# Issue pacing of the expert row scatters on the Pool queue in the overlapped phase

A Trainium2 kernel in raw Bass, reviewed for correctness before it was run.

## The reference

~~~python
import numpy as np
import jax
import jax.numpy as jnp
def _softmax(x, axis=-1):
    return jax.nn.softmax(x, axis=axis)
def _gelu(x):
    return jax.nn.gelu(x, approximate=True)
def _silu(x):
    return jax.nn.silu(x)
def _sigmoid(x):
    return jax.nn.sigmoid(x)
def _layernorm(x, axis=-1, eps=1e-05):
    m = jnp.mean(x, axis=axis, keepdims=True)
    v = jnp.var(x, axis=axis, keepdims=True)
    return (x - m) / jnp.sqrt(v + eps)
def _scatter_add(tgt, idx, src, axis=0):
    return tgt.at[idx].add(src)
def _segment_sum(src, seg, n):
    return jax.ops.segment_sum(src, seg, n)
kernel_name = 'mk_conv_attn_hybrid_d2_conv_nchw512_r4_3dd836'
def setup_inputs(seed: int=0):
    np.random.seed(seed)
    _w = jnp.asarray
    def _rec_inputs():
        import jax
        import jax.numpy as jnp
        _gk = jax.random.key(seed)
        x = -0.0002928 + 1 * jax.random.normal(jax.random.fold_in(_gk, 1), (8, 128, 32, 32), jnp.float32)
        return x
    x = _rec_inputs()
    def _L0_conv_setup():
        import jax, jax.numpy as jnp
        import numpy as np
        import math
        B, C, H, W = (8, 128, 32, 32)
        NH = 8
        G = 32
        EPS = 1e-06
        def group_norm(x, gamma, beta, groups=G, eps=EPS):
            b, c, h, w = x.shape
            xr = x.reshape(b, groups, c // groups, h, w)
            mu = xr.mean(axis=(2, 3, 4), keepdims=True)
            var = xr.var(axis=(2, 3, 4), keepdims=True)
            xn = ((xr - mu) * jax.lax.rsqrt(var + eps)).reshape(b, c, h, w)
            return xn * gamma[None, :, None, None] + beta[None, :, None, None]
        def conv2d(x, w, b, pad):
            y = jax.lax.conv_general_dilated(x, w, window_strides=(1, 1), padding=[(pad, pad), (pad, pad)], dimension_numbers=('NCHW', 'OIHW', 'NCHW'))
            return y + b[None, :, None, None]
        key = jax.random.key(seed)
        ks = jax.random.split(key, 20)
        def n(k, shape, s=0.02):
            return jax.random.normal(k, shape, dtype=jnp.float32) * s
        f32 = jnp.float32
        return {'hidden_states': jax.random.normal(ks[0], (B, C, H, W), dtype=f32), 'pre_g': jnp.ones(C, f32), 'pre_b': jnp.zeros(C, f32), 'norm_g': jnp.ones(C, f32), 'norm_b': jnp.zeros(C, f32), 'post_g': jnp.ones(C, f32), 'post_b': jnp.zeros(C, f32), 'pos_emb': n(ks[1], (1, C, 32, 32)), 'wq': n(ks[2], (C, C)), 'wk': n(ks[3], (C, C)), 'wv': n(ks[4], (C, C)), 'wq0': n(ks[5], (C // 2, C)), 'wq1': n(ks[6], (C // 2, C)), 'wk0': n(ks[7], (C // 2, C)), 'wk1': n(ks[8], (C // 2, C)), 'wv0': n(ks[9], (C // 2, C)), 'wv1': n(ks[10], (C // 2, C)), 'sa_w1': n(ks[11], (C // 8, C, 1, 1)), 'sa_b1': jnp.zeros(C // 8, f32), 'sa_w2': n(ks[12], (C // 8, C // 8, 3, 3)), 'sa_b2': jnp.zeros(C // 8, f32), 'sa_w3': n(ks[13], (1, C // 8, 1, 1)), 'sa_b3': jnp.zeros(1, f32), 'ff_w1': n(ks[14], (C, 2 * C)), 'ff_b1': jnp.zeros(C, f32), 'ff_w2': n(ks[15], (C, C)), 'ff_b2': jnp.zeros(C, f32), 'out_w': n(ks[16], (C, C)), 'out_b': jnp.zeros(C, f32)}
    _L0_conv_all = _L0_conv_setup()
    _L0_conv_in = {k: v for k, v in _L0_conv_all.items() if k in ('pre_g', 'pre_b', 'norm_g', 'norm_b', 'post_g', 'post_b', 'pos_emb', 'wq', 'wk', 'wv', 'wq0', 'wq1', 'wk0', 'wk1', 'wv0', 'wv1', 'sa_w1', 'sa_b1', 'sa_w2', 'sa_b2', 'sa_w3', 'sa_b3', 'ff_w1', 'ff_b1', 'ff_w2', 'ff_b2', 'out_w', 'out_b')}
    del _L0_conv_all
    def _L1_attn_setup():
        import jax, jax.numpy as jnp
        import numpy as np
        NUM_HEADS = 8
        SCALE = 16 ** (-0.5)
        key = jax.random.key(seed)
        k1, k2 = jax.random.split(key)
        B, S, D = (4, 512, 128)
        x = jax.random.normal(k1, (B, S, D), dtype=jnp.float32)
        w_qkv = jax.random.normal(k2, (D, 3 * D), dtype=jnp.float32) * D ** (-0.5)
        return {'x': x, 'w_qkv': w_qkv}
    _L1_attn_all = _L1_attn_setup()
    _L1_attn_in = {k: v for k, v in _L1_attn_all.items() if k in ('w_qkv',)}
    del _L1_attn_all
    def _L1_ffn_setup():
        import jax, jax.numpy as jnp
        import numpy as np
        TOP_K = 2
        key = jax.random.key(seed)
        ks = jax.random.split(key, 4)
        B, S, D, H, E = (2, 1024, 128, 512, 8)
        scale_in = 1.0 / np.sqrt(D)
        scale_h = 1.0 / np.sqrt(H)
        return {'x': jax.random.normal(ks[0], (B, S, D), dtype=jnp.float32), 'gate_w': jax.random.normal(ks[1], (D, E), dtype=jnp.float32) * scale_in, 'gate_b': jnp.zeros((E,), dtype=jnp.float32), 'w1': jax.random.normal(ks[2], (E, D, H), dtype=jnp.float32) * scale_in, 'b1': jnp.zeros((E, H), dtype=jnp.float32), 'w2': jax.random.normal(ks[3], (E, H, D), dtype=jnp.float32) * scale_h, 'b2': jnp.zeros((E, D), dtype=jnp.float32)}
    _L1_ffn_all = _L1_ffn_setup()
    _L1_ffn_in = {k: v for k, v in _L1_ffn_all.items() if k in ('gate_w', 'gate_b', 'w1', 'b1', 'w2', 'b2')}
    del _L1_ffn_all
    return {'x': x, 'L0_conv_pre_g': _L0_conv_in['pre_g'], 'L0_conv_pre_b': _L0_conv_in['pre_b'], 'L0_conv_norm_g': _L0_conv_in['norm_g'], 'L0_conv_norm_b': _L0_conv_in['norm_b'], 'L0_conv_post_g': _L0_conv_in['post_g'], 'L0_conv_post_b': _L0_conv_in['post_b'], 'L0_conv_pos_emb': _L0_conv_in['pos_emb'], 'L0_conv_wq': _L0_conv_in['wq'], 'L0_conv_wk': _L0_conv_in['wk'], 'L0_conv_wv': _L0_conv_in['wv'], 'L0_conv_wq0': _L0_conv_in['wq0'], 'L0_conv_wq1': _L0_conv_in['wq1'], 'L0_conv_wk0': _L0_conv_in['wk0'], 'L0_conv_wk1': _L0_conv_in['wk1'], 'L0_conv_wv0': _L0_conv_in['wv0'], 'L0_conv_wv1': _L0_conv_in['wv1'], 'L0_conv_sa_w1': _L0_conv_in['sa_w1'], 'L0_conv_sa_b1': _L0_conv_in['sa_b1'], 'L0_conv_sa_w2': _L0_conv_in['sa_w2'], 'L0_conv_sa_b2': _L0_conv_in['sa_b2'], 'L0_conv_sa_w3': _L0_conv_in['sa_w3'], 'L0_conv_sa_b3': _L0_conv_in['sa_b3'], 'L0_conv_ff_w1': _L0_conv_in['ff_w1'], 'L0_conv_ff_b1': _L0_conv_in['ff_b1'], 'L0_conv_ff_w2': _L0_conv_in['ff_w2'], 'L0_conv_ff_b2': _L0_conv_in['ff_b2'], 'L0_conv_out_w': _L0_conv_in['out_w'], 'L0_conv_out_b': _L0_conv_in['out_b'], 'L1_attn_w_qkv': _L1_attn_in['w_qkv'], 'L1_ffn_gate_w': _L1_ffn_in['gate_w'], 'L1_ffn_gate_b': _L1_ffn_in['gate_b'], 'L1_ffn_w1': _L1_ffn_in['w1'], 'L1_ffn_b1': _L1_ffn_in['b1'], 'L1_ffn_w2': _L1_ffn_in['w2'], 'L1_ffn_b2': _L1_ffn_in['b2']}
def reference(x, L0_conv_pre_g, L0_conv_pre_b, L0_conv_norm_g, L0_conv_norm_b, L0_conv_post_g, L0_conv_post_b, L0_conv_pos_emb, L0_conv_wq, L0_conv_wk, L0_conv_wv, L0_conv_wq0, L0_conv_wq1, L0_conv_wk0, L0_conv_wk1, L0_conv_wv0, L0_conv_wv1, L0_conv_sa_w1, L0_conv_sa_b1, L0_conv_sa_w2, L0_conv_sa_b2, L0_conv_sa_w3, L0_conv_sa_b3, L0_conv_ff_w1, L0_conv_ff_b1, L0_conv_ff_w2, L0_conv_ff_b2, L0_conv_out_w, L0_conv_out_b, L1_attn_w_qkv, L1_ffn_gate_w, L1_ffn_gate_b, L1_ffn_w1, L1_ffn_b1, L1_ffn_w2, L1_ffn_b2):
    import jax
    import jax.numpy as jnp
    def _L0_conv_ref(hidden_states, pre_g, pre_b, norm_g, norm_b, post_g, post_b, pos_emb, wq, wk, wv, wq0, wq1, wk0, wk1, wv0, wv1, sa_w1, sa_b1, sa_w2, sa_b2, sa_w3, sa_b3, ff_w1, ff_b1, ff_w2, ff_b2, out_w, out_b):
        import jax, jax.numpy as jnp
        import numpy as np
        import math
        B, C, H, W = (8, 128, 32, 32)
        NH = 8
        G = 32
        EPS = 1e-06
        def group_norm(x, gamma, beta, groups=G, eps=EPS):
            b, c, h, w = x.shape
            xr = x.reshape(b, groups, c // groups, h, w)
            mu = xr.mean(axis=(2, 3, 4), keepdims=True)
            var = xr.var(axis=(2, 3, 4), keepdims=True)
            xn = ((xr - mu) * jax.lax.rsqrt(var + eps)).reshape(b, c, h, w)
            return xn * gamma[None, :, None, None] + beta[None, :, None, None]
        def conv2d(x, w, b, pad):
            y = jax.lax.conv_general_dilated(x, w, window_strides=(1, 1), padding=[(pad, pad), (pad, pad)], dimension_numbers=('NCHW', 'OIHW', 'NCHW'))
            return y + b[None, :, None, None]
        b, c, h, w = hidden_states.shape
        S = h * w
        residual = hidden_states
        x = group_norm(hidden_states, pre_g, pre_b)
        x = x + pos_emb
        s1 = jax.nn.silu(conv2d(x, sa_w1, sa_b1, 0))
        s2 = jax.nn.silu(conv2d(s1, sa_w2, sa_b2, 1))
        spatial_weights = jax.nn.sigmoid(conv2d(s2, sa_w3, sa_b3, 0))
        spatial_enhanced = x * spatial_weights
        sh = group_norm(x, norm_g, norm_b).reshape(b, c, S).transpose(0, 2, 1)
        enc = sh
        hd = c // NH
        def split_heads(t):
            return t.reshape(b, S, NH, hd).transpose(0, 2, 1, 3)
        qh = split_heads(sh @ wq.T)
        kh = split_heads(enc @ wk.T)
        vh = split_heads(enc @ wv.T)
        scores = jnp.einsum('bhqd,bhkd->bhqk', qh, kh) / math.sqrt(hd)
        probs = jax.nn.softmax(scores, axis=-1)
        standard_out = jnp.einsum('bhqk,bhkd->bhqd', probs, vh)
        standard_out = standard_out.transpose(0, 2, 1, 3).reshape(b, S, c)
        msh = spatial_enhanced.reshape(b, c, S).transpose(0, 2, 1)
        parts = []
        for wqm, wkm, wvm in ((wq0, wk0, wv0), (wq1, wk1, wv1)):
            qm = msh @ wqm.T
            km = enc @ wkm.T
            vm = enc @ wvm.T
            sc = jnp.einsum('bqd,bkd->bqk', qm, km) / math.sqrt(qm.shape[-1])
            parts.append(jnp.einsum('bqk,bkd->bqd', jax.nn.softmax(sc, axis=-1), vm))
        multi_out = jnp.concatenate(parts, axis=-1)
        combined = jnp.concatenate([standard_out, multi_out], axis=-1)
        fused = jax.nn.silu(combined @ ff_w1.T + ff_b1) @ ff_w2.T + ff_b2
        final = fused @ out_w.T + out_b
        final = final.transpose(0, 2, 1).reshape(b, c, h, w)
        final = group_norm(final, post_g, post_b)
        return final + residual
    def _L1_attn_ref(x, w_qkv):
        import jax, jax.numpy as jnp
        import numpy as np
        NUM_HEADS = 8
        SCALE = 16 ** (-0.5)
        B, S, D = x.shape
        H = NUM_HEADS
        Dh = D // H
        qkv = x @ w_qkv
        q, k, v = jnp.split(qkv, 3, axis=-1)
        def heads(t):
            return t.reshape(B, S, H, Dh).transpose(0, 2, 1, 3)
        q, k, v = (heads(q), heads(k), heads(v))
        dots = jnp.einsum('bhqd,bhkd->bhqk', q, k) * SCALE
        attn = jax.nn.softmax(dots, axis=-1)
        out = jnp.einsum('bhqk,bhkd->bhqd', attn, v)
        return out.transpose(0, 2, 1, 3).reshape(B, S, D)
    def _L1_ffn_ref(x, gate_w, gate_b, w1, b1, w2, b2):
        import jax, jax.numpy as jnp
        import numpy as np
        TOP_K = 2
        B, S, D = x.shape
        E = gate_w.shape[1]
        flat_x = x.reshape(-1, D)
        gate_logits = flat_x @ gate_w + gate_b
        raw_weights = jax.nn.softmax(gate_logits, axis=-1)
        top_w, top_idx = jax.lax.top_k(raw_weights, TOP_K)
        one_hot = jax.nn.one_hot(top_idx, E, dtype=flat_x.dtype)
        gate_output = (one_hot * top_w[..., None]).sum(axis=-2)
        h = jax.nn.gelu(jnp.einsum('td,edh->teh', flat_x, w1) + b1, approximate=False)
        expert_out = jnp.einsum('teh,ehd->ted', h, w2) + b2
        combined = jnp.einsum('ted,te->td', expert_out, gate_output)
        return combined.reshape(B, S, -1)
    def _gn(v, G=32, eps=1e-05):
        B_, C_, H_, W_ = v.shape
        g = v.reshape(B_, G, C_ // G, H_, W_)
        m = jnp.mean(g, axis=(2, 3, 4), keepdims=True)
        s = jnp.var(g, axis=(2, 3, 4), keepdims=True)
        return ((g - m) / jnp.sqrt(s + eps)).reshape(v.shape)
    def _ln_c(v, eps=1e-06):
        m = jnp.mean(v, axis=1, keepdims=True)
        s = jnp.var(v, axis=1, keepdims=True)
        return (v - m) / jnp.sqrt(s + eps)
    def _ln_t(v, eps=1e-05):
        m = jnp.mean(v, axis=-1, keepdims=True)
        s = jnp.var(v, axis=-1, keepdims=True)
        return (v - m) / jnp.sqrt(s + eps)
    def _to_tokens(v):
        B_, C_, H_, W_ = v.shape
        return v.reshape(B_, C_, H_ * W_).transpose(0, 2, 1)
    def _from_tokens(t, like):
        B_, C_, H_, W_ = like.shape
        return t.transpose(0, 2, 1).reshape(B_, C_, H_, W_)
    x = _L0_conv_ref(x, L0_conv_pre_g, L0_conv_pre_b, L0_conv_norm_g, L0_conv_norm_b, L0_conv_post_g, L0_conv_post_b, L0_conv_pos_emb, L0_conv_wq, L0_conv_wk, L0_conv_wv, L0_conv_wq0, L0_conv_wq1, L0_conv_wk0, L0_conv_wk1, L0_conv_wv0, L0_conv_wv1, L0_conv_sa_w1, L0_conv_sa_b1, L0_conv_sa_w2, L0_conv_sa_b2, L0_conv_sa_w3, L0_conv_sa_b3, L0_conv_ff_w1, L0_conv_ff_b1, L0_conv_ff_w2, L0_conv_ff_b2, L0_conv_out_w, L0_conv_out_b)
    t = _to_tokens(x)
    t = t + _L1_attn_ref(_ln_t(t), L1_attn_w_qkv)
    t = t + _L1_ffn_ref(_ln_t(t), L1_ffn_gate_w, L1_ffn_gate_b, L1_ffn_w1, L1_ffn_b1, L1_ffn_w2, L1_ffn_b2)
    x = _from_tokens(t, x)
    return x
_drawn_inputs = setup_inputs
def setup_inputs(seed=0):
    import zlib
    import numpy as np
    out = dict(_drawn_inputs(seed))
    spreads = {'L0_conv_pre_g': (1.0, 0.6),
     'L0_conv_pre_b': (0.0, 0.8),
     'L0_conv_norm_g': (1.0, 0.6),
     'L0_conv_norm_b': (0.0, 0.8),
     'L0_conv_post_g': (1.0, 0.2),
     'L0_conv_post_b': (0.0, 0.1),
     'L0_conv_sa_b1': (0.0, 0.8),
     'L0_conv_sa_b2': (0.0, 2.0),
     'L0_conv_ff_b1': (0.0, 0.459),
     'L0_conv_ff_b2': (0.0, 0.1),
     'L0_conv_out_b': (0.0, 0.1),
     'L1_ffn_gate_b': (0.0, 0.276),
     'L1_ffn_b1': (0.0, 0.509),
     'L1_ffn_b2': (0.0, 0.325)}
    factors = {'L0_conv_pos_emb': 8.0,
     'L0_conv_wq': 8.0,
     'L0_conv_wk': 8.0,
     'L0_conv_wv': 8.0,
     'L0_conv_wq0': 8.0,
     'L0_conv_wq1': 8.0,
     'L0_conv_wk0': 8.0,
     'L0_conv_wk1': 8.0,
     'L0_conv_wv0': 8.0,
     'L0_conv_wv1': 8.0,
     'L0_conv_sa_w1': 8.0,
     'L0_conv_sa_w2': 8.0,
     'L0_conv_sa_w3': 8.0,
     'L0_conv_ff_w1': 7.648}
    for name, (base, spread) in spreads.items():
        noise = np.random.default_rng([zlib.crc32(name.encode()), seed]).standard_normal(out[name].shape)
        drawn = base * np.exp(spread * noise) if base else spread * noise
        out[name] = jnp.asarray(drawn.astype(out[name].dtype))
    for name, factor in factors.items():
        out[name] = (out[name] * factor).astype(out[name].dtype)
    return out
~~~

## The kernel before

This version passed the check below.

Parts that the change does not touch are left out, as marked.

~~~python
from contextlib import ExitStack
import concourse.bass as bass
from concourse import mybir
F32 = mybir.dt.float32
BF16 = mybir.dt.bfloat16
U32 = mybir.dt.uint32
I32 = mybir.dt.int32
ACT = mybir.ActivationFunctionType
ALU = mybir.AluOpType
AX = mybir.AxisListType
P = 128
S = 1024
HALF = 512
NT = S // P
NH = 8
HD = P // NH
GH = 4
RUNS = (3, 2, 1)
PIECES = sum(RUNS)
ROWS = PIECES * HD
NE = 8
HID = 512
NC = HID // P
SIDE = 32
MULTI = 2
MD = 64
STEPS = 16
TILES = 2 * S // P + NE - 1
GROUP = 4
GROUPS = -(-TILES // GROUP)
WBUFS = 8
VW = HD + 1
ROUTES = 2 * NT
EPS_GN, EPS_LN = 1e-6, 1e-5
SC = 0
OB = 4
SM = 5
MX = 6
WEIGHTS = ["wk", "wq", "wv", "wkB", "wqB", "wvB", "ffa", "ffb", "ff2", "out",
           "wvm", "wkm0", "wkm1", "wqm0", "wqm1", "ident", "group", "ones"]
VECTORS = ["pre_g", "pre_b", "norm_g", "norm_b", "post_g", "post_b", "ff_b1", "ff_b2", "out_b",
           "sa_b1", "sa_b2", "sa_b3", "neg_half"]
HEAD_BLOCKS = NH * NT * 2
ALL_BLOCKS = HEAD_BLOCKS + MULTI * NT * 2
UNIT = HEAD_BLOCKS // 4
A_FRONT = 64
B_EARLY = 44
FAMILIES = {"a0": (0, 0, A_FRONT, 0), "a1": (0, A_FRONT, ALL_BLOCKS, 1), "b": (1, 0, HEAD_BLOCKS, 0)}
START_WINDOW = {0: ["pre"], 1: ["norm"]}
CONV_WINDOW = {0: ["turn_a1_1"], 1: ["tro0"], 2: ["tro1"], 3: ["tro2"], 4: ["tro3"], 8: ["tra0"], 9: ["trn0"],
# ... lines 51 to 53 left out
CONV_EXTRA = {5: ["stats_e"], 7: ["norm_e"], 15: ["routes"], 21: ["gates"], 30: ["biases"]}
PARTS_WINDOW = {2: ["tra3"], 4: ["tob0"], 6: ["tob1"], 12: ["tg0"], 14: ["tg1"]}
EXPERT_WINDOW = {1: ["ff1"], 2: ["ff2"], 3: ["outp"], 4: ["post"], 5: ["tg2"], 7: ["tr_x"], 8: ["tg3"], 10: ["tr_nb"],
                 11: ["kB"], 12: ["qB"], 13: ["vB"], 14: ["tg4"], 17: ["tg5"], 25: ["turn_b_0"]}
TOKEN_WINDOW = {1: ["pre"], 4: ["turn_b_1"], 5: ["norm"], 8: ["kA0"], 9: ["kA1"], 10: ["qA0"], 11: ["qA1"],
# ... lines 59 to 61 left out
FIRST_WINDOW = {0: ["kA0"], 1: ["kA1"], 2: ["qA0"], 3: ["qA1"], 4: ["c10"], 5: ["c11"], 6: ["vA0"], 7: ["vA1"],
                8: ["vm0"], 9: ["vm1"], 10: ["c2"], 13: ["c30"], 15: ["c31"], 16: ["turn_a0_0"]}
TOKEN_EXTRA = {0: ["start_pre"], 3: ["start_x1"], 7: ["start_xh"]}
CONV_BLOCKS = (4, 3, 3, 3, 3, 1, 3, 2, 4, 4, 2) + (4, 3, 4, 2, 3, 5, 5, 4, 2) + (4,) * 8 + (0,) * 4
TOKEN_BLOCKS = (5, 5, 5, 5) + (4,) * 8 + (5, 5, 5, 5, 4, 4, 4) + (5, 5, 5, 5, 6, 6) + (5, 5, 5, 6, 6, 5) + (0,)
HALVES = {"ff2": ("ff_act", "ff2_half"), "outp": ("ff2", "outp_half"), "tr_x": ("xr", "trx_half"),
          "tr_nb": ("ln_b", "trn_half"), "kB": ("xh_b", "kb_half"), "qB": ("xh_b", "qb_half")}
PAIR_SLOT = 14
SLOT_PAIRS = 2
TURN_PAIR = UNIT // 2
BETWEEN_PAIRS = {0: "tg4", 7: "tg5", TURN_PAIR: "turn_b_0"}
LAST_NORM = ("tro", "trn", "logits", "slots", "trg", "b2")
LAST_TILES = {0: ["tg0", "tg1"], 5: ["tg2"], 9: ["tg3"], 13: ["tg4"], 17: ["tg5"]}
LAST_RESULT = {0: ["res0", "res1"]}
SLOTS = TILES + 2
# ... lines 77 to 117 left out
def build(nc, x, pos, wts, vecs, sa1, sa2, sa3, w1, b1, w2, b2, gw, gb, iota, out):
    NB = x.shape[0]
    ctx = ExitStack()
    with ctx:
        def sb(name, shape, dt=F32):
            return ctx.enter_context(nc.sbuf_tensor(name, shape, dt))
        def sem(name):
            return ctx.enter_context(nc.semaphore(name))
        ps = ctx.enter_context(nc.psum_tensor("ps", [P, 8, HALF], F32))
# ... lines 127 to 232 left out
        parts_dram = nc.dram_tensor("parts_dram", (2, 2, P, 3, S), BF16, kind="Internal").ap()
        maxrow_dram = nc.dram_tensor("maxrow_dram", (2, 5, 3, 2 * NT, P), BF16, kind="Internal").ap()
        x_dram = nc.dram_tensor("x_dram", (TILES * P, P), F32, kind="Internal").ap()
        y_dram = nc.dram_tensor("y_dram", (TILES * P, P), F32, kind="Internal").ap()
# ... lines 237 to 251 left out
        hid_ready, gelu_done, y_ready, y_used = sem("hid_ready"), sem("gelu_done"), sem("y_ready"), sem("y_used")
        rows_scattered = sem("rows_scattered")
        rows_gathered = [sem("rows_gathered0"), sem("rows_gathered1")]
        rows_loaded, y_stored = ([sem(f"{n}{k}") for k in range(2)] for n in ("rows_loaded", "y_stored"))
# ... lines 256 to 316 left out
                dve.memset(one_b[:, :], 1.0).then_inc(consts_set, 1)
                dve.memset(ps[:, OB, :], 1.0).then_inc(consts_set, 1)
                dve.memset(sa2x[:, :, :], 0.0).then_inc(consts_set, 1)
                dve.wait_ge(weights_in, 16 * 14)
                dve.wait_ge(consts_set, 7)
                dve.tensor_copy(sa2x[:, :, 0:HD], sa2w[:, :, :]).then_inc(consts_set, 1)
                at_b2 = VECTORS.index("sa_b2")
                dve.tensor_scalar(half_2[:, :], vec2[:, at_b2:at_b2 + 1], 0.5, None, ALU.mult).then_inc(consts_set, 1)
                for i, name in enumerate(("ff_b1", "sa_b1", "sa_b2", "sa_b3")):
                    dve.tensor_scalar(half_b[:, i:i + 1], v(name), 0.5, None, ALU.mult).then_inc(consts_set, 1)
                dve.memset(both[:, :, :], 0.0).then_inc(consts_set, 1)
                dve.memset(run_a[:, :, :], 0.0).then_inc(consts_set, 1)
                dve.memset(run_b[:, :, :], 0.0).then_inc(consts_set, 1)
                dve.tensor_scalar(step_e[:, :, :], iow[:, :, :], float(P), None, ALU.mult).then_inc(consts_set, 1)
                dve.wait_ge(pool_set, 5)
                dve.tensor_scalar(below[:, :], int_a[:, 0:P], 0.0, -1.0, ALU.is_gt, ALU.add).then_inc(int_used, 1)
                dve.wait_ge(pool_set, 6)
                dve.tensor_scalar(tri_e[:, :, :].rearrange("p a b -> p (a b)"), int_a[:, 0:NE * NE], 0.0, float(P),
                                  ALU.is_gt, ALU.mult).then_inc(int_used, 1)
                dve.wait_ge(pool_set, 7)
                dve.tensor_copy(tile_at[:, :, :].rearrange("p a b -> p (a b)"), int_a[:, :]).then_inc(int_used, 1)
                dve.wait_ge(int_used, 3)
                stripes = ta[:, 0:P].rearrange("p (j c) -> p j c", c=2 * HD)
                dve.memset(stripes[:, :, 0:HD], 1.0).then_inc(consts_set, 1)
                dve.memset(stripes[:, :, HD:2 * HD], 0.0).then_inc(consts_set, 1)
                dve.wait_ge(consts_set, 19)
                dve.tensor_tensor(ta[:, P:2 * P], ta[:, 0:P], w("ident"), ALU.mult).then_inc(consts_set, 1)
                dve.wait_ge(consts_set, 20)
                dve.tensor_reduce(even[:, :], ta[:, P:2 * P], AX.X, ALU.add).then_inc(consts_set, 1)
                dve.tensor_copy(w("wkm0")[:, MD:P], w("wkm1")[:, MD:P]).then_inc(consts_set, 1)
                dve.tensor_copy(w("wqm0")[:, MD:P], w("wqm1")[:, MD:P]).then_inc(consts_set, 1)
                dve.wait_ge(consts_set, 23)
        def sync_program(sp, img, conv, experts, token, front, small):
            def spread_parts(a, i):
                sp.wait_ge(done[f"{'kq'[i]}3_{'ab'[a]}"], 2 if a == 0 else 1)
                sp.dma_start(parts_dram[a, i], parts[:, i, :, :]).then_inc(parts_out[a][i], 16)
            def spread_group(a, i, g):
                sp.wait_ge(parts_out[a][i], 16)
                for run, count in enumerate(RUNS):
                    first = sum(RUNS[0:run])
                    for j in range(count):
                        dst = (ks, qs)[i][HD * (first + j):HD * (first + j + 1), slot_of(a, g), :, :]
                        src = parts_dram[a, i, :, (j, run)[i], :].rearrange("(h two d) s -> two d h s", two=2, d=HD)
                        sp.dma_start(dst, src[g]).then_inc(spread[a][g], 16)
            def spread_max(f, u):
                a, _, _, first = FAMILIES[f]
                n = u - first + 1
                sp.wait_ge(rows_split[f], n)
                sp.dma_start(maxrow_dram[a, u].rearrange("r c s -> c r s"), maxrow[:, u % 2, :, :]).then_inc(rows_out[f], 16)
                sp.wait_ge(rows_out[f], 16 * n)
                if u < 4:
                    sp.dma_start(qs[ROWS:ROWS + 3, slot_of(a, u // 2), :, cols(u % 2)],
                                 maxrow_dram[a, u].rearrange("r (h t) s -> r h (t s)", h=GH)).then_inc(rows_in[f], 16)
                else:
                    for m in range(MULTI):
                        sp.dma_start(mrow[MD * m:MD * m + 3, :],
                                     maxrow_dram[a, u, :, m * NT:(m + 1) * NT, :].rearrange("r t s -> r (t s)")
                                     ).then_inc(rows_in[f], 16)
            def fetch(i):
                k = i % WBUFS
                if i == 3 and conv:
                    sp.wait_ge(blocks_used["a1"], ALL_BLOCKS - A_FRONT)
                elif i == 4 and conv:
                    sp.wait_ge(small_full, small["tra3"])
                elif 5 <= i < WBUFS and conv:
                    sp.wait_ge(mpv_done, STEPS)
                    sp.wait_ge(keys_added, 2 * (NT - 2))
                if i >= WBUFS:
                    sp.wait_ge(y_ready, i - WBUFS + 1)
                e = sp.value_load(tile_e[0:1, i:i + 1], min_val=0, max_val=NE - 1)
                for j, src in enumerate((w1, w2)):
                    sp.dma_start(expert_bufs[k][:, j, :], src[:, bass.ds(e, 1), :].rearrange("p a c -> p (a c)")
                                 ).then_inc(weights_ready[k], 16)
            def load_rows(g):
                if g >= 2:
                    sp.wait_ge(small_full, small[f"tg{g - 2}"])
                elif conv:
                    sp.wait_ge(pv_done[0], 2 * STEPS)
                n = min(GROUP, TILES - GROUP * g)
                sp.dma_start(rows_x[g % 2][:, 0:n * P].rearrange("p (t c) -> p t c", t=n),
                             x_dram[GROUP * P * g:(GROUP * g + n) * P, :].rearrange("(t p) c -> p t c", p=P)
                             ).then_inc(rows_loaded[g % 2], 16)
            def store_rows(g):
                sp.wait_ge(y_used, g + 1)
                n = min(GROUP, TILES - GROUP * g)
                sp.dma_start(y_dram[GROUP * P * g:(GROUP * g + n) * P, :].rearrange("(t p) c -> p t c", p=P),
                             rows_y[g % 2][:, 0:n * P].rearrange("p (t c) -> p t c", t=n)).then_inc(y_stored[g % 2], 16)
            def load_next():
                sp.wait_ge(done["xr"], 2)
                sp.dma_start(xin[:, :], x[bass.ds((img + 1) % NB, 1)].rearrange("a p s -> (a p) s")).then_inc(x_in, 16)
            if conv:
                spread_max("a1", 1)
                spread_max("a1", 2)
            if conv:
                spread_max("a1", 3)
                spread_max("a1", 4)
            if experts:
                sp.wait_ge(done["tile_e"], 1)
                for i in range(4):
                    fetch(i)
                sp.wait_ge(rows_scattered, 16 * ROUTES)
                load_rows(0)
                load_rows(1)
                for i in range(4, TILES):
                    fetch(i)
                    if i in (7, 8):
                        load_rows(i - 5)
                    if i in (12, 16, 20):
                        store_rows(i // GROUP - 3)
                    if i in (12, 16):
                        load_rows(4 + i // 16)
                    if i == 18 and token and front:
                        load_next()
            elif token:
                load_next()
            if token:
                sp.wait_ge(pv_done[0], 2 * STEPS)
                spread_parts(1, 0)
                spread_parts(1, 1)
                spread_group(1, 0, 0)
                spread_group(1, 1, 0)
            if experts:
                store_rows(GROUPS - 3)
                store_rows(GROUPS - 2)
            if token:
                spread_max("b", 0)
            if experts:
                store_rows(GROUPS - 1)
            if token:
                for i in range(2):
                    spread_group(1, i, 1)
                spread_max("b", 1)
            if token and not front:
                spread_max("b", 2)
                spread_max("b", 3)
            if front:
                spread_parts(0, 0)
                spread_group(0, 0, 0)
                spread_parts(0, 1)
                if token:
                    spread_max("b", 2)
                spread_group(0, 1, 0)
                if token:
                    spread_max("b", 3)
            if front:
                if token:
                    sp.wait_ge(pv_done[1], STEPS)
                for i in range(2):
                    spread_group(0, i, 1)
            if experts and token:
                sp.wait_ge(small_free, small["res1"])
                last = (img - 1 + NB) % NB
                sp.dma_start(out[bass.ds(last, 1)].rearrange("a p s -> (a p) s"), xe[:, :]).then_inc(out_done, 16)
            elif experts:
                for h in range(2):
                    sp.wait_ge(small_free, small[f"res{h}"])
                    sp.dma_start(out[NB - 1, :, cols(h)], xe[:, cols(h)]).then_inc(out_done, 16)
            if front:
                spread_max("a0", 0)
                sp.wait_ge(spread[0][0], 16 * 2 * PIECES)
                sp.wait_ge(spread[0][1], 16 * 2 * PIECES)
                sp.wait_ge(rows_in["a0"], 16)
            if experts:
                sp.wait_ge(out_done, 16 if token else 32)
        def pool_program(pool, conv, experts, token, front, small):
            def rstd(name, n):
                pool.wait_ge(done[name.replace("rstd", "var")], 1)
                pool.tensor_tensor(rs[:, 0:n], vn[:, 0:n], v("neg_half").to_broadcast([P, n]),
                                   ALU.pow).then_inc(done[name], 1)
            def gather_rows():
                pool.wait_ge(y_stored[0], 16 * ((GROUPS + 1) // 2))
                pool.wait_ge(y_stored[1], 16 * (GROUPS // 2))
                for h in range(2):
                    for k in range(2):
                        for t in range(4 * h, 4 * h + 4):
                            if token and front and (h, k, t) == (1, 1, 4):
                                rstd("pre_rstd", 1)
                            pool.indirect_dma_start(
                                out=routed[:, k, t, :], out_offset=None, in_=y_dram,
                                in_offset=bass.IndirectOffsetOnAxis(ap=slot_u[:, k, t:t + 1], axis=0)
                            ).then_inc(rows_gathered[h], 16)
            def combine_rows():
                pool.wait_ge(rows_gathered[0], 8 * ROUTES)
                pool.wait_ge(rows_gathered[1], 8 * ROUTES)
                pool.wait_ge(done["gate_k"], 1)
                for k in range(2):
                    pool.tensor_tensor(routed[:, k, :, :], routed[:, k, :, :],
                                       gate_k[:, k, :].unsqueeze(2).to_broadcast([P, NT, P]), ALU.mult
                                       ).then_inc(done["weighted"], 1)
                for k in range(2):
                    pool.wait_ge(done["weighted"], k + 1)
                    if k == 1:
                        pool.wait_ge(done["combined"], 1)
                    pool.tensor_tensor(toke[:, :, :], toke[:, :, :], routed[:, k, :, :], ALU.add
                                       ).then_inc(done["combined"], 1)
            if experts:
                rstd("ln_rstd_e", NT)
                pool.wait_ge(done["slots"], 1)
                for k in range(2):
                    for t in range(NT):
                        pool.indirect_dma_start(
                            out=x_dram, out_offset=bass.IndirectOffsetOnAxis(ap=slot_u[:, k, t:t + 1], axis=0),
                            in_=lnt[:, t, :], in_offset=None).then_inc(rows_scattered, 16)
                pool.wait_ge(rows_scattered, 16 * ROUTES)
            if experts and not token:
                gather_rows()
            if token:
                rstd("post_rstd", 1)
                rstd("ln_rstd_b", NT)
                if experts:
                    gather_rows()
                if experts and not front:
                    combine_rows()
            if front:
                if not (token and experts):
                    rstd("pre_rstd", 1)
                rstd("norm_rstd", 1)
                for i, x in enumerate("kq"):
                    for h in range(2):
                        pool.wait_ge(done[f"{x}2_a"], h + 1)
                        pool.tensor_tensor(parts[:, i, 2, cols(h)], rem[:, cols(h)], parts[:, i, 1, cols(h)],
                                           ALU.subtract).then_inc(done[f"{x}3_a"], 1)
                if token and experts:
                    combine_rows()
                for h in range(2):
                    pool.wait_ge(done["tanh1"], h + 1)
                    pool.wait_ge(small_free, small[f"c1{h}"])
                    for dx in range(3):
                        qd = slice(32 * dx, 32 * dx + 32)
                        lo, hi = max(0, 1 - dx), min(SIDE, SIDE + 1 - dx)
                        def shifted(ap):
                            return ap[qd, cols(h)].rearrange("p (y x) -> p y x", x=SIDE)[:, :, lo + dx - 1:hi + dx - 1]
                        dst = conv_in[qd, 1 + 16 * h:17 + 16 * h, lo:hi]
                        pool.tensor_tensor(dst, shifted(ta), shifted(tb), ALU.mult).then_inc(done["conv_in_dx"], 1)
                        pool.wait_ge(done["conv_in_dx"], 3 * h + dx + 1)
                        pool.tensor_tensor(dst, dst, shifted(tb), ALU.add).then_inc(done["conv_in"], 1)
                for h in range(2):
                    pool.wait_ge(small_free, small[f"c3{h}"])
                    pool.tensor_tensor(gated[:, cols(h)], ta[:, cols(h)], x1[:, cols(h)], ALU.mult
                                       ).then_inc(done["gated"], 1)
                    pool.wait_ge(done["gated"], 2 * h + 1)
                    pool.tensor_tensor(gated[:, cols(h)], gated[:, cols(h)], x1[:, cols(h)], ALU.add
                                       ).then_inc(done["gated"], 1)
                pool.wait_ge(done["gated"], 4)
            if experts:
                pool.wait_ge(done["combined"], 2)
                pool.dma_reset(range(rows_scattered.num, rows_gathered[1].num + 1))
        def tensor_program(pe, conv, experts, token, front, small):
            def start_small(name):
                if small[name] > 1:
                    pe.wait_ge(small_free, small[name] - 1)
            def max_block(f, j):
                a, first, _, _ = FAMILIES[f]
                u = unit_of(j)
                h, t, k = block_of(j)
                n = j - first
                if (f, j) == ("a0", 0):
                    pe.wait_ge(spread[0][0], 16 * 2 * PIECES)
                    if token:
                        pe.wait_ge(blocks_used["b"], HEAD_BLOCKS)
                if f == "b" and j == B_EARLY:
                    pe.wait_ge(spread[1][0], 16 * 2 * PIECES)
                if f == "b" and j == 2 * UNIT:
                    pe.wait_ge(spread[1][1], 16 * 2 * PIECES)
                if u == 4:
                    if h == 0:
                        multi_pair(j)
                    return
                if n >= 2:
                    pe.wait_ge(blocks_used[f], n - 1)
                slot, tile = slot_of(a, u // 2), u % 2 * NT // 2 + t
                pe.matmul(ps[:, MX + n % 2, :], qs[0:ROWS, slot, h, tile * P:(tile + 1) * P],
                          ks[0:ROWS, slot, h, cols(k)], start=True, stop=True).then_inc(blocks_ready[f], 1)
            def multi_pair(j):
                _, t, k = block_of(j)
                if j == HEAD_BLOCKS:
                    pe.wait_ge(small_free, small["km1"])
                    pe.wait_ge(small_free, small["qm1"])
                pe.wait_ge(blocks_used["a1"], j - A_FRONT)
                for m in range(MULTI):
                    rows = slice(MD * m, MD * (m + 1))
                    pe.matmul(ps[:, MX + m, :], qmh[rows, t * P:(t + 1) * P], kmh[rows, cols(k)],
                              start=True, stop=True).then_inc(blocks_ready["a1"], 1)
            def early_pair(d):
                j = 2 * d
                h, t, k = block_of(j)
                tile = unit_of(j) * NT // 2 + t
                if d == 0:
                    pe.wait_ge(done["k_even"], 1)
                    pe.wait_ge(done["q1_b"], 2)
                    pe.wait_ge(blocks_used["a1"], ALL_BLOCKS - A_FRONT)
                before = d - 1 if d - 1 in BETWEEN_PAIRS else d - 2
                if before >= 0:
                    pe.wait_ge(blocks_used["b"], 2 * (before + 1))
                if d == 2:
                    pe.wait_ge(small_free, small["vB"])
                if d - 2 in BETWEEN_PAIRS and (experts or d - 2 == TURN_PAIR):
                    pe.wait_ge(small_free, small[BETWEEN_PAIRS[d - 2]])
                for i in range(2):
                    rows = slice(32 * (h + i), 32 * (h + i + 1))
                    pe.matmul(early_banks(d)[:, i, :], parts[rows, 1, 0, tile * P:(tile + 1) * P],
                              k_even[rows, cols(k)], start=True, stop=True).then_inc(blocks_ready["b"], 1)
            def transposes(bank, src, count=4, rows=P):
                for t in range(count):
                    mm = pe.transpose(ps[0:rows, bank, t * P:(t + 1) * P], src(t), w("ident"))
                return mm
            def half_product(weight, src, h, m=P):
                return pe.matmul(ps[0:m, SM, :], weight, src[:, cols(h)], start=True, stop=True)
            def small_product(name):
                start_small(name)
                if name.startswith("turn"):
                    _, f, u = name.split("_")
                    u = int(u)
                    if (f, u) != ("a1", 1):
                        pe.wait_ge(max_ready[f], u - FAMILIES[f][1] // UNIT + 1)
                    mm = pe.transpose(ps[0:2 * NT, SM, 0:P], negmax[:, u, :], w("ident"))
                elif name.startswith("tra"):
                    f = int(name[3:])
                    pe.wait_ge(o_taken[0], f + 1)
                    mm = transposes(SM, lambda t: oatt[:, f, t * P:(t + 1) * P])
                elif name.startswith("tob"):
                    q = int(name[3:])
                    mm = transposes(SM, lambda t: tok[:, 4 * q + t, :])
                elif name in ("pre", "norm", "post"):
                    pe.wait_ge(done[f"{name}_stats"], 1)
                    mm = pe.matmul(ps[:, SM, 0:2], w("group"), mv[:, 0, :], start=True, stop=True)
                elif name in ("kA0", "kA1", "qA0", "qA1"):
                    pe.wait_ge(done["xh_a"], 1)
                    mm = half_product(w("w" + name[0]), xh, int(name[2]))
                elif name in ("vA0", "vA1", "vm0", "vm1"):
                    h = int(name[2])
                    for t in range(4):
                        tt = 4 * h + t
                        mm = pe.matmul(ps[:, SM, t * P:(t + 1) * P], xh[:, tt * P:(tt + 1) * P],
                                       w("wv" if name[1] == "A" else "wvm"), start=True, stop=True)
                elif name in ("c10", "c11"):
                    pe.wait_ge(done["x1"], 1)
                    mm = half_product(sa1w[:, :], x1, int(name[2]), 96)
                elif name == "c2":
                    pe.wait_ge(done["conv_in"], 6)
                    for dy in range(3):
                        for h in range(2):
                            mm = pe.matmul(ps[32 * h:32 * h + 32, SM, :], sa2x[:, dy, :],
                                           conv_in[:, 16 * h + dy:16 * h + dy + 16, :].rearrange("p y x -> p (y x)"),
                                           start=(dy == 0), stop=(dy == 2))
                elif name in ("c30", "c31"):
                    rows = slice(32 * int(name[2]), 32 * int(name[2]) + 32)
                    pe.wait_ge(done["conv2"], 1)
                    mm = pe.matmul(ps[:, SM, :], sa3x[rows, :], conv2[rows, 0:HALF], start=True, stop=True)
                elif name.startswith("km"):
                    mm = half_product(w("wkm0"), xh, int(name[2]))
                elif name.startswith("qm"):
                    mm = half_product(w("wqm0"), gated, int(name[2]))
                elif name.startswith("tro"):
                    f = int(name[3:])
                    if f == 3:
                        pe.wait_ge(last_taken, 1)
                    mm = transposes(SM, lambda t: oatt[:, f, t * P:(t + 1) * P])
                elif name.startswith("trn"):
                    h = int(name[3:])
                    pe.wait_ge(done["ln_e"], 1)
                    mm = transposes(SM, lambda t: lnt[:, 4 * h + t, :])
                elif name == "logits":
                    pe.wait_ge(done["xe"], 2)
                    for t in range(NT):
                        mm = pe.matmul(ps[:, SM, t * NE:(t + 1) * NE], xe[:, t * P:(t + 1) * P], gww[:, :],
                                       start=True, stop=True)
                elif name.startswith("trg"):
                    h = int(name[3:])
                    pe.wait_ge(done["gates"], 1)
                    mm = transposes(SM, lambda t: gate[:, 4 * h + t, :], rows=NE)
                elif name == "slots":
                    pe.wait_ge(done["routes"], 1)
                    pe.matmul(ps[:, SM, 0:NT * NE], below[:, :], both[:, 4:NT + 4, :].rearrange("p t e -> p (t e)"),
                              start=True, stop=False)
                    pe.matmul(ps[:, SM, 0:NT * NE], w("ones"), run_a[:, 4:NT + 4, :].rearrange("p t e -> p (t e)"),
                              start=False, stop=True)
                    mm = pe.matmul(ps[:, SM, NT * NE:(NT + 1) * NE], w("ones"), run_a[:, NT + 3, :], start=True, stop=True)
                elif name.startswith("tg"):
                    g = int(name[2:])
                    pe.wait_ge(rows_loaded[g % 2], 16 * (g // 2 + 1))
                    mm = transposes(SM, lambda t: rows_x[g % 2][:, t * P:(t + 1) * P], min(GROUP, TILES - GROUP * g))
                elif name.startswith("res"):
                    h = int(name[3:])
                    pe.wait_ge(done["combined"], 2 if token else h + 1)
                    mm = transposes(SM, lambda t: toke[:, 4 * h + t, :])
                elif name.startswith("b2"):
                    h = int(name[2:])
                    pe.wait_ge(done["gate_t"], 1 + h)
                    for t in range(4):
                        tt = 4 * h + t
                        mm = pe.matmul(ps[:, SM, t * P:(t + 1) * P], low[:, tt * P:(tt + 1) * P], b2w[:, :],
                                       start=True, stop=True)
                elif name == "ff1":
                    for q in range(2):
                        bank = ps[:, pair_bank(q), :]
                        pe.matmul(bank, w("ffa"), oatt[:, q, :], start=True, stop=False)
                        pe.wait_ge(mo_taken, q + 1)
                        mm = pe.matmul(bank, w("ffb"), omul[:, cols(q)], start=False, stop=True)
                        if q == 0:
                            mm.then_inc(done["ff1_half"], 1)
# ... lines 718 to 896 left out
        def scalar_program(act, conv, experts, token, front, small):
# ... lines 898 to 904 left out
            def small_product(name):
# ... lines 906 to 946 left out
                elif name == "ff1":
                    if experts:
                        act.wait_ge(rows_scattered, 16 * ROUTES)
                    act.wait_ge(done["ff1_half"], 1)
                    act.activation(ta[:, cols(0)], ps[:, pair_bank(0), :], ACT.Tanh, bias=half_b[:, 0:1], scale=0.5
# ... lines 952 to 1521 left out
def kernel(**inputs):
# ... lines 1523 to 1527 left out
    NB = g["x"].shape[0]
# ... lines 1529 to 1576 left out
    for name, a in arrays.items():
        a = np.ascontiguousarray(a)
        feed[f"in_{name}"] = a
        args.append(nc.dram_tensor(f"in_{name}", a.shape, mybir.dt.from_np(a.dtype), kind="ExternalInput").ap())
    out = nc.dram_tensor("out_0", (NB, P, S), F32, kind="ExternalOutput").ap()
# ... lines 1582 to 1585 left out
~~~

## The change

The 16 indirect DMAs that scatter normalised token rows into `x_dram` were all issued back to back on the Pool queue. In phases where the expert work overlaps the next image's convolution and attention, each scatter now waits until its predecessors have landed, so at most one is outstanding. The phase that runs experts without `conv` keeps the back-to-back issue. Row addresses, data and final counts stay the same.

~~~diff
--- before.py
+++ after.py
@@ -513,8 +513,10 @@
                 rstd("ln_rstd_e", NT)
                 pool.wait_ge(done["slots"], 1)
                 for k in range(2):
                     for t in range(NT):
+                        if conv and (k, t) != (0, 0):
+                            pool.wait_ge(rows_scattered, 16 * (NT * k + t))
                         pool.indirect_dma_start(
                             out=x_dram, out_offset=bass.IndirectOffsetOnAxis(ap=slot_u[:, k, t:t + 1], axis=0),
                             in_=lnt[:, t, :], in_offset=None).then_inc(rows_scattered, 16)
                 pool.wait_ge(rows_scattered, 16 * ROUTES)
~~~

## The check

The check is the build for the chip, then a run in the instruction-level simulator with its race detector on. The run must end, and the outputs must be finite and agree with the reference within bounds. The ways it can end:

A. it passes
B. a data race: two accesses to the same memory (SBUF, PSUM or DRAM) that nothing orders, a PSUM bank conflict among them
C. a semaphore race: a wait that different increments can meet, or an increment or clear that is not ordered with a wait and can change what the wait sees
D. deadlock or hang: instructions wait on each other for ever, whether the build finds the cycle, the simulator stops, or the run times out
E. NaN or inf turns up in an output or on the way
F. wrong values: finite, but they differ from the reference by more than the check allows
G. a read of memory that was never written or still holds another tile's data, or an access out of bounds
H. the build refuses the kernel: no space, an operand or instruction that the hardware rules do not allow, or a check of the builder such as low-precision accumulation
I. the chip stops the program with an error

## The review, before the run

**Counts on `rows_scattered`.** The constants give `NT = 8` and `ROUTES = 2 * NT = 16`. Each `indirect_dma_start` adds 16, so the total is 256. The new line is `pool.wait_ge(rows_scattered, 16 * (NT * k + t))`.
- At (0,1) it asks for 16 with one scatter issued.
- At (0,7) it asks for 112 with seven issued.
- At (1,0) it asks for 128 with eight issued.
- At (1,7) it asks for 240 with fifteen issued.

Every threshold equals 16 times the scatters already issued in program order, so no wait asks for an increment that comes later. The trip (0,0) is excluded and would have been a wait for 0 anyway. The closing `pool.wait_ge(rows_scattered, 16 * ROUTES)` still sees 256.

**Partial counts of a shared DMA semaphore.** The DMA page of the Trainium skill warns that with two DMAs in flight on one semaphore, early increments of the second can satisfy a wait meant for the first. Here scatter n+1 is issued only after the wait for 16·n. At each new wait only the full completion of all n issued scatters can reach the value, so the set of increments is unique. `spread_max` already uses this pattern in the passing version, with `sp.wait_ge(rows_out[f], 16 * n)`. The other waiters, SP before `load_rows(0)` and ACT in `ff1`, use only the full 256.

**Reset between trips.** Old and new waits are both absolute, so the semaphore must start at zero. The old code already needed this, since a stale 256 would have let SP's wait through at once. Pool ends the phase with `pool.dma_reset(range(rows_scattered.num, rows_gathered[1].num + 1))`, after `combined` reaches 2. The new waits come earlier on that same engine, so they add no unordered wait against that reset.

**Deadlock.** A scatter needs `slot_u`, `lnt` and the destination. Pool waits on `done["slots"]` before the first one, and nothing a scatter needs is produced by a later Pool instruction. Pool already blocked on all 16 completions before continuing to `post_rstd`, `ln_rstd_b`, the gathers and `conv_in`. The new waits are implied by that block, so they add no edge to a later instruction and cannot close a cycle. SP's `load_rows`, PE's `tg0` and ACT's `ff1` may start later, but their conditions are the same.

**Data hazards.** `lnt` is read by the scatters for longer. Anything that overwrites it, or memory shared with it, had to be ordered after the scatters before this change. ACT's `act.wait_ge(rows_scattered, 16 * ROUTES)` in `ff1` is the visible guard and still waits for the last scatter. `slot_u` is also read by `gather_rows`, later on the same engine. `x_dram` is read by `load_rows(g)` only after the full 256. The change adds order and removes none.

**Scope of `conv`.** When `conv` is false, the Python condition emits nothing and the instruction stream is as before. When it is true, 15 plain waits appear. `conv` is a parameter of `pool_program`, and `NT`, `k` and `t` are build-time integers.

**Shapes, dtypes, initialisation, numerics.** No operand, offset, tile or arithmetic changes. There are no new PSUM accesses and no new allocation. Scatter destinations are the same, and serialising them cannot change which row a slot holds.

**Time.** The skill's DMA page puts fixed cost near 2 µs per DMA. Fifteen exposed completions cost roughly 30 µs per overlapped image at worst. That delays the expert tiles and may lengthen the phase, but it is no hang.

**Least trusted place.** The zero start of `rows_scattered` in each trip deserves the least trust, since the code that encloses the phases is not shown. The old waits at 256 depended on the same thing and passed.

Chances: A 95%, B 1%, C 1.5%, D 1.5%, E 0.2%, F 0.3%, G 0.2%, H 0.2%, I 0.1%.

Forecast: A

## The result

The version passed the check.

## An earlier try

An earlier version of this change failed with a semaphore race:

~~~text
SemaphoreRace: Pool (I-4354) waits for semaphore $162 rows_gathered0 >= 16, which can be met by Pool (I-4348) (incremented it to 16) and also by Pool (I-4351) (incremented it to 32): on hardware the wait may pass after either.
~~~

From that version to this one:

~~~diff
--- before.py
+++ after.py
@@ -483,25 +483,20 @@
                 pool.wait_ge(done[name.replace("rstd", "var")], 1)
                 pool.tensor_tensor(rs[:, 0:n], vn[:, 0:n], v("neg_half").to_broadcast([P, n]),
                                    ALU.pow).then_inc(done[name], 1)
             def gather_rows():
                 pool.wait_ge(y_stored[0], 16 * ((GROUPS + 1) // 2))
                 pool.wait_ge(y_stored[1], 16 * (GROUPS // 2))
                 for h in range(2):
                     for k in range(2):
                         for t in range(4 * h, 4 * h + 4):
-                            if token and front and (h, k, t) == (0, 1, 3):
+                            if token and front and (h, k, t) == (1, 1, 4):
                                 rstd("pre_rstd", 1)
-                            at = 4 * k + t % 4
-                            if at >= 2:
-                                pool.wait_ge(rows_gathered[h], 16 * (at - 1))
-                            elif h == 1:
-                                pool.wait_ge(rows_gathered[0], 16 * (NT - 1 + at))
                             pool.indirect_dma_start(
                                 out=routed[:, k, t, :], out_offset=None, in_=y_dram,
                                 in_offset=bass.IndirectOffsetOnAxis(ap=slot_u[:, k, t:t + 1], axis=0)
                             ).then_inc(rows_gathered[h], 16)
             def combine_rows():
                 pool.wait_ge(rows_gathered[0], 8 * ROUTES)
                 pool.wait_ge(rows_gathered[1], 8 * ROUTES)
                 pool.wait_ge(done["gate_k"], 1)
                 for k in range(2):
@@ -513,19 +508,19 @@
                     if k == 1:
                         pool.wait_ge(done["combined"], 1)
                     pool.tensor_tensor(toke[:, :, :], toke[:, :, :], routed[:, k, :, :], ALU.add
                                        ).then_inc(done["combined"], 1)
             if experts:
                 rstd("ln_rstd_e", NT)
                 pool.wait_ge(done["slots"], 1)
                 for k in range(2):
                     for t in range(NT):
-                        if (k, t) != (0, 0):
+                        if conv and (k, t) != (0, 0):
                             pool.wait_ge(rows_scattered, 16 * (NT * k + t))
                         pool.indirect_dma_start(
                             out=x_dram, out_offset=bass.IndirectOffsetOnAxis(ap=slot_u[:, k, t:t + 1], axis=0),
                             in_=lnt[:, t, :], in_offset=None).then_inc(rows_scattered, 16)
                 pool.wait_ge(rows_scattered, 16 * ROUTES)
             if experts and not token:
                 gather_rows()
             if token:
                 rstd("post_rstd", 1)
~~~

## Why

The change adds one wait to the scatter loop, `pool.wait_ge(rows_scattered, 16 * (NT * k + t))`, under `if conv and (k, t) != (0, 0):`. It holds because every threshold equals the full count of the scatters issued so far.

**Unique meeting of each wait.** Before trip (k, t), Pool has issued `NT * k + t` scatters, each with `.then_inc(rows_scattered, 16)`.
- At (0,1) one scatter is issued and the wait asks for 16.
- At (0,2) two are issued and it asks for 32.
- At (1,0) eight are issued and it asks for 128.
- At (1,7) fifteen are issued and it asks for 240.

The wait before scatter n+1 has already seen scatters 1 to n−1 complete, so only scatter n is outstanding. Its completion is the only event that can bring the semaphore to the threshold.

**The earlier try shows the failing form.** It paced `gather_rows` with `if at >= 2: pool.wait_ge(rows_gathered[h], 16 * (at - 1))`. At trip h = 0, at = 2, two gathers have been issued and the wait asks for 16. No line makes the first gather finish before the second, so either completion can satisfy it. The tool said this: `rows_gathered0 >= 16` "can be met by Pool (I-4348) (incremented it to 16) and also by Pool (I-4351) (incremented it to 32)". With nothing ordering the two gathers, the one DMA of slack in the threshold made a semaphore race.

The next branch of that try had the same shape. `pool.wait_ge(rows_gathered[0], 16 * (NT - 1 + at))` at h = 1, at = 0 asks for 112 when eight gathers could give 128. The message shown does not name that wait.

**What this version kept.** Relative to the try, both gather waits are gone. The gathers are issued without pacing waits, and `combine_rows` waits for them at the full count, `pool.wait_ge(rows_gathered[0], 8 * ROUTES)`, which is 128 for the eight gathers on each semaphore. The scatter waits remain, now only where `conv` holds.

**No cycle.** The waiter comes after its holder in Pool's program, since scatter n is issued before the wait for its count. Pool already stopped at `pool.wait_ge(rows_scattered, 16 * ROUTES)` before any later work, so nothing new depends on a later instruction. A threshold one scatter higher, `16 * (NT * k + t + 1)`, would wait for a scatter standing after the wait and would hang (not run).

**Other waiters.** SP before `load_rows(0)` and ACT in `ff1` both wait for `16 * ROUTES`, which is 256, the full total. `pool.dma_reset(...)` comes later on Pool than all the new waits, so the reset is ordered after them.

**Data.** No address or operand changes. `x_dram` is still read only after 256.

**Not settled.** The try differs from the passing version in three ways: the gather waits, the place of `rstd("pre_rstd", 1)`, and scatter waits without the `conv` condition. The message names only a gather wait. Whether scatter waits without `conv` would pass alone was not run, though their counts are the same. Whether the pacing helps in time is not shown either.

## On a chip

The passing run does not show how the paced scatters behave in time on a chip, or that the pacing is needed there. The Trainium skill's page on DMA bandwidth and descriptors says a DMA's data has landed only at the full count of 16, and that two DMAs sharing a semaphore can fill each other's partial counts. The new waits fit that rule because at most one scatter is outstanding at each of them; this rests on that page and on the code, not on a chip run.

## The review in hindsight

The forecast was right. The step that decided it was the count in the first two paragraphs: "Every threshold equals 16 times the scatters already issued in program order". The conclusion followed that only the full completion of all issued scatters can reach the value. The earlier try supports that this was the property to check: the gather wait that the race detector named asked for one DMA less than had been issued.

The deadlock argument was also sound, since Pool's existing wait for `16 * ROUTES` already implied all the new ones. The doubt about the zero start of `rows_scattered` was reasonable, and the review noted that the old waits already relied on it. No real flaw shows.

## What to carry to other kernels

When waits are added to pace DMAs that share one semaphore, compare each threshold with 16 times the DMAs issued before it. Equality is not enough by itself: check too that the semaphore starts at zero and that no other or later DMA can increment it before the wait passes, unless that DMA is ordered after the completion of all the counted ones. If the threshold leaves one DMA of slack and nothing orders the completions, as with the earlier try's `16 * (at - 1)` at its first wait, two completions can meet it, and there the detector reported a semaphore race. To wait for one DMA while others stay in flight, use a semaphore per in-flight slot.
